# A change to a kernel

A Trainium2 kernel in raw Bass. Each change is traced through the code before it is run; then its result is given, and at the end why.

## The inputs

From the reference program:

~~~python
kernel_name = 'mk_gnn_ffn_d1_gnn_r8_9b589e'
~~~

The reference program's inputs, by name, type and shape:

~~~text
x: float32 [6250, 256]
src: int32 [200000]
dst: int32 [200000]
edge_attr_4: float32 [200000, 4]
edge_attr_8: float32 [200000, 8]
node_vec1: float32 [6250, 1]
L0_gnn_W_sc0: float32 [64, 64]
L0_gnn_W_sc1: float32 [64, 64]
L0_gnn_W_lin1_0: float32 [64, 64]
L0_gnn_W_lin1_1: float32 [64, 64]
L0_gnn_fc_w0: float32 [8, 64]
L0_gnn_fc_w1: float32 [64, 256]
L0_gnn_W_lin2_0: float32 [128, 64]
L0_gnn_W_lin2_1: float32 [128, 64]
L0_ffn_router_w: float32 [8, 256]
L0_ffn_w1: float32 [8, 256, 256]
L0_ffn_b1: float32 [8, 256]
L0_ffn_w2: float32 [8, 256, 256]
L0_ffn_b2: float32 [8, 256]
~~~

## The kernel

This version passes the check below. Parts that the changes do not touch are left out, as marked.

~~~python
from contextlib import ExitStack
import numpy as np
import concourse.bass as bass
from concourse import mybir
F32 = mybir.dt.float32
F32R = mybir.dt.float32r
I32 = mybir.dt.int32
U32 = mybir.dt.uint32
ALU = mybir.AluOpType
ACT = mybir.ActivationFunctionType
AX = mybir.AxisListType
P = 128
N, E = 6250, 200000
MUL, NB, RN = 64, 8, 64
D = 4 * MUL
Y = 2 * D
NT = -(-N // P)
SUBS, QS = 4, 4
WIN = QS * P
GROUP = SUBS * WIN
GT = SUBS * QS
NG = -(-E // GROUP)
BLK = 4
NBLK = -(-NG // BLK)
NGP = NBLK * BLK
EPAD = NGP * GROUP
RANKS = P // SUBS
# ... lines 28 to 33 left out
STEP_NODES = CW // BLK
# ... lines 35 to 43 left out
WINDOW_AT = [2 * (pos % 2) + pos // 2 for pos in range(SUBS)]
# ... lines 45 to 53 left out
def since(eng, sem, value):
    if not isinstance(value, int) or value > 0:
        eng.wait_ge(sem, value)
def unrolled(step):
    for g in range(NG):
        step(g // 8, g % 8)
def by_groups(eng, step):
# ... lines 61 to 63 left out
    with eng.Fori(2, NG // 8) as i:
        for s in range(8):
            step(i, s)
    for s in range(NG % 8):
        step(NG // 8, s)
class Chain:
    def __init__(self, eng, sem):
        self.eng, self.sem, self.count = eng, sem, 0
    def then(self, ins):
        self.count += 1
        ins.then_inc(self.sem, 1)
        self.eng.wait_ge(self.sem, self.count)
def gnn_moe(nc, x, z, zt, src, dst, dst_nat, firsts, bases, sh, e8, wlin, wsc, fc0, fc1, w_l20, w_l21,
            router_t, w1, b1, w2, b2, out):
    h_table = nc.dram_tensor("h_table", (NT * P, D), F32, kind="Internal").ap()
    xnT_d = nc.dram_tensor("xnT_d", (NC, P, CT, D), F32, kind="Internal").ap()
    y_sums = nc.dram_tensor("y_sums", (NPAD, Y), F32, kind="Internal").ap()
    with ExitStack() as whole:
        def sb(name, shape, dt=F32, ctx=whole):
            return ctx.enter_context(nc.sbuf_tensor(name, shape, dt))
        def semw(name):
            return whole.enter_context(nc.semaphore(name))
# ... lines 86 to 92 left out
        w1_hi = sb("w1_hi", [P, NE, 2, D], F32R)
        w1_lo = sb("w1_lo", [P, NE, 2, D], F32R)
        w2_s = sb("w2_s", [P, NE, 2, D])
        b1_s = sb("b1_s", [P, NE, 2])
        b2_s = sb("b2_s", [NE, D])
        fc0_s = sb("fc0_s", [48, P])
        fc1_s = sb("fc1_s", [P, D])
# ... lines 100 to 102 left out
        rank = sb("rank", [P, NG * GT])
        ncol = sb("ncol", [P, NG])
        flag = sb("flag", [1, 1], I32)
        src_s = [sb(f"src_s{k}", [P, BLK * GT], I32) for k in range(2)]
        sh_s = [sb(f"sh_s{k}", [P, BLK * GT, 4]) for k in range(2)]
        zrow = sb("zrow", [P, CW])
        e8_s = [sb(f"e8_s{v}", [48, WIN]) for v in range(2)]
        src_in = [semw(f"src_in{k}") for k in range(2)]
# ... lines 111 to 114 left out
        def load_src(sp, b, half):
            sp.dma_start(src_s[half][:, :], src[bass.ds(b, 1), :, :].rearrange("b p t -> (b p) t")).then_inc(src_in[half], 16)
        def load_sh(sp, b, half):
            sp.dma_start(sh_s[half][:, :, :].rearrange("p t c -> p (t c)"), sh[bass.ds(b, 1), :, :].rearrange("b p t -> (b p) t")).then_inc(sh_in[half], 16)
        def load_z(sp, c):
            sp.dma_start(zrow[:, :], z[:, bass.ds(c * CW, CW)].to_broadcast((P, CW))).then_inc(zrow_in, 16)
        def load_e8(sp, g, v):
            for h in range(2):
                sp.dma_start(e8_s[v][32 * h:32 * h + 2 * NB, :], e8[bass.ds(g, 1), h, :, :].rearrange("g f e -> (g f) e")).then_inc(e8_in[v], 16)
        with ExitStack() as c1:
            def s1(name, shape, dt=F32):
                return sb(name, shape, dt, c1)
            def sem(name):
                return c1.enter_context(nc.semaphore(name))
            LOADS = [(0, 3), (3, 7), (7, 14), (14, 21), (21, 28), (28, 35), (35, 42), (42, 49)]
            PAIRS = NC
            X_all = s1("X_all", [P, NT, D])
# ... lines 132 to 136 left out
            xn = [s1(f"xn{u}", [P, CT, D]) for u in range(3)]
            xnT_p = [s1(f"xnT_p{u}", [P, CT, D]) for u in range(4)]
            hrow = [s1(f"hrow{u}", [P, CT, D]) for u in range(4)]
            dst_a = s1("dst_a", [NG, GROUP + 1], I32)
            dst_i = s1("dst_i", [P, NG * GT], I32)
            dst_f = s1("dst_f", [NG, GROUP + 1])
            diff = s1("diff", [NG, GROUP])
            base_bf = s1("base_bf", [P, NG, SUBS])
            base_i = s1("base_i", [NG, 2, SUBS], I32)
            base_f = s1("base_f", [NG, 2, SUBS])
            base_b = s1("base_b", [P, NG, SUBS], I32)
            ncol_i = s1("ncol_i", [P, NG], I32)
            nodes = s1("nodes", [P, 1])
            off = s1("off", [P, NG])
            bad = s1("bad", [P, 8])
            tps = [c1.enter_context(nc.psum_tensor(f"tps{u}", [P, CT, D], F32)) for u in range(2)]
            lin_ps = [c1.enter_context(nc.psum_tensor(f"lin_ps{u}", [P, CT, D], F32)) for u in range(2)]
            flag_ps = c1.enter_context(nc.psum_tensor("flag_ps", [P, 512], F32))
            x_in = [sem(f"x_in{c}") for c in range(len(LOADS))]
            w_in, wl_in, z_in, dst_in, base_in = sem("w_in"), sem("wl_in"), sem("z_in"), sem("dst_in"), sem("base_in")
            pool_const, pool_step, check_step = sem("pool_const"), sem("pool_step"), sem("check_step")
            dve_step, bn_done, var_ready, std_ready = sem("dve_step"), sem("bn_done"), sem("var_ready"), sem("std_ready")
            const_ready, w_scaled = sem("const_ready"), sem("w_scaled")
            xn_ready, tr_ready, xnT_ready, lin_ready, h_ready = (
                sem("xn_ready"), sem("tr_ready"), sem("xnT_ready"), sem("lin_ready"), sem("h_ready"))
            h_out = [sem(f"h_out{u}") for u in range(4)]
            xnT_out = [sem(f"xnT_out{u}") for u in range(4)]
            bad_ready, bad_ps = sem("bad_ready"), sem("bad_ps")
# ... lines 165 to 168 left out
            with nc.Block() as block:
                @block.sync
                def _(sp):
                    sp.dma_start(dst_a[:, :], bass.AP(dst_nat.tensor, 0, [[GROUP, NG], [1, GROUP + 1]])).then_inc(dst_in, 16)
                    sp.dma_start(base_i[:, :, :], firsts).then_inc(dst_in, 16)
                    sp.dma_start(dst_i[:, :], dst[:, 0:NG * GT]).then_inc(base_in, 16)
                    sp.dma_start(base_b[:, :, :].rearrange("p g j -> p (g j)"),
                                 bases.rearrange("j g -> (j g)")[None, 0:NG * SUBS].to_broadcast((P, NG * SUBS))).then_inc(base_in, 16)
                    for j in range(SUBS):
                        sp.dma_start(ncol_i[j * RANKS:(j + 1) * RANKS, :],
                                     bases[SUBS + j:SUBS + j + 1, :].to_broadcast((RANKS, NG))).then_inc(base_in, 16)
                    for p in range(PAIRS):
# ... lines 181 to 186 left out
                        sp.dma_start(h_table.rearrange("(t p) d -> p t d", p=P)[:, CT * p:CT * p + n, :], hrow[u][:, 0:n, :]).then_inc(h_out[u], 16)
# ... lines 188 to 197 left out
                def _(pool):
# ... lines 199 to 206 left out
                    pool.sem_inc(pool_const, 1)
# ... lines 208 to 214 left out
                    for j in range(SUBS):
                        chain.then(pool.iota(off[j * RANKS:(j + 1) * RANKS, :], [[-STEP_NODES, NG]], base=0, channel_multiplier=1,
# ... lines 217 to 221 left out
                    chain.then(pool.tensor_tensor(diff[:, :], dst_f[:, 1:GROUP + 1], dst_f[:, 0:GROUP], ALU.subtract))
                    chain.then(pool.tensor_scalar(diff[:, :], diff[:, :], 0.0, None, ALU.is_lt))
                    n = GROUP // 2
# ... lines 225 to 227 left out
                    chain.then(pool.tensor_tensor(bad[0:NG, 0:1], diff[:, 0:1], diff[:, 1:2], ALU.add))
                    chain.then(pool.tensor_tensor(bad[0:NG, 2:3], base_f[:, 0, 0:1], nodes[0:NG, :], ALU.subtract))
                    chain.then(pool.tensor_tensor(diff[:, 0:SUBS], base_f[:, 1, :], base_f[:, 0, :], ALU.subtract))
                    chain.then(pool.tensor_scalar(diff[:, 0:SUBS], diff[:, 0:SUBS], float(RANKS - 1), None, ALU.is_gt))
                    chain.then(pool.tensor_tensor(diff[:, 0:2], diff[:, 0:2], diff[:, 2:4], ALU.add))
                    chain.then(pool.tensor_tensor(bad[0:NG, 1:2], diff[:, 0:1], diff[:, 1:2], ALU.add))
# ... lines 234 to 241 left out
                    for q in range(QS):
                        to = rank[:, :].rearrange("p (g q j) -> p g q j", q=QS, j=SUBS)[:, :, q, :]
# ... lines 244 to 249 left out
                def _(act):
# ... lines 251 to 263 left out
                    def h_of(p):
                        u, n = p % 4, pair_tiles(p)
                        act.wait_ge(lin_ready, p + 1)
                        since(act, h_out[u], 16 * (p // 4))
# ... lines 268 to 270 left out
                    for p in range(PAIRS):
# ... lines 272 to 276 left out
                        since(act, lin_ready, p - 3)
                        since(act, xnT_out[u], 16 * (p // 4))
# ... lines 279 to 297 left out
                def _(pe):
                    pe.wait_ge(pool_const, 1)
                    pe.wait_ge(w_scaled, 1)
                    def lin(p):
                        pe.wait_ge(xnT_ready, p + 1)
                        since(pe, h_ready, p - 1)
# ... lines 304 to 307 left out
                    for p in range(PAIRS):
                        pe.wait_ge(xn_ready, p + 1)
                        since(pe, xnT_ready, p - 1)
# ... lines 311 to 321 left out
                def _(dve):
# ... lines 323 to 325 left out
                        dve.wait_ge(x_in[c], 16)
                        for t in range(*LOADS[c]):
                            last = dve.bn_stats(st[:, t, :], X_all[:, t, :])
                        last.then_inc(bn_done, 1)
                        dve.wait_ge(bn_done, c + 1)
                        for t in range(*LOADS[c]):
                            last = dve.bn_aggr(mv[:, t, :], st[:, t, :])
                        last.then_inc(var_ready, 1)
                    stats(0)
                    dve.wait_ge(z_in, 16)
                    for c, (a, b) in enumerate(LOADS):
                        if c + 1 < len(LOADS):
                            stats(c + 1)
                        dve.wait_ge(std_ready, c + 1)
                        chain.then(dve.reciprocal(rz[:, a:b], std[:, a:b]))
                        chain.then(dve.tensor_tensor(rz[:, a:b], rz[:, a:b], zcol[:, a:b], ALU.mult))
                        for t in range(a, b):
                            p = t // CT
                            if t % CT == 0:
                                since(dve, tr_ready, p - 2)
                            last = dve.tensor_scalar(xn[p % 3][:, t % CT, :], X_all[:, t, :], mv[:, t, 0:1], rz[:, t:t + 1], ALU.subtract, ALU.mult)
                            if t % CT == pair_tiles(p) - 1:
                                last.then_inc(xn_ready, 1)
                    dve.wait_ge(bad_ps, 1)
                    dve.tensor_scalar(flag[:, :], flag_ps[0:1, 0:1], 0.0, None, ALU.is_gt)
        with ExitStack() as c2:
            def s2(name, shape, dt=F32):
                return sb(name, shape, dt, c2)
            def sem(name):
# ... lines 355 to 360 stand in the diff
            part = [s2(f"part{k}", [P, Y]) for k in range(8)]
            S = s2("S", [P, S_COLS])
            yT = s2("yT", [P, 4, CW])
            xnT = s2("xnT", [P, CT, D])
            X = [s2(f"X{k}", [P, CT, D]) for k in range(2)]
            X_last = s2("X_last", [P, 1, D])
            tn = s2("tn", [P, CT, D])
            tnT = s2("tnT", [P, 2, CW])
            t_hi = [s2(f"t_hi{k}", [P, 2, CW], F32R) for k in range(2)]
            t_lo = [s2(f"t_lo{k}", [P, 2, CW], F32R) for k in range(2)]
            g_s = [s2(f"g_s{k}", [P, 2, CW]) for k in range(2)]
            st2 = s2("st2", [P, CT, 6])
            mv2 = s2("mv2", [P, CT, 2])
            std2 = s2("std2", [P, CT])
            rstd2 = s2("rstd2", [P, CT])
            rest, prob = s2("rest", [P, CT, NE]), s2("prob", [P, CT, NE])
            pick = [s2(f"pick{n}", [P, CT, NE]) for n in range(2)]
            top = [s2(f"top{n}", [P, CT]) for n in range(3)]
            comb = [s2(f"comb{k}", [P, CT, NE]) for k in range(2)]
            combT = s2("combT", [NE, CW])
            before = s2("before", [P, P])
            dcol_i = s2("dcol_i", [P, 1], I32)
            dcol = s2("dcol", [P, 1])
            first = s2("first", [P, 2])
            row_s = [s2(f"row_s{k}", [P, 1], U32) for k in range(2)]
            w_ps = [c2.enter_context(nc.psum_tensor(f"w_ps{k}", [P, 2, 2, D], F32)) for k in range(2)]
            y_ps = c2.enter_context(nc.psum_tensor("y_ps", [P, Y], F32))
            pair = c2.enter_context(nc.psum_tensor("pair", [P, 2, 512], F32))
            misc = pair[:, 0, :]
            h_ps = pair[:, 1, :].rearrange("p (m n) -> p m n", m=2)
# ... lines 391 to 396 stand in the diff
            X_in = [sem(f"X_in{k}") for k in range(2)]
            X_last_in, xnT_in = sem("X_last_in"), sem("xnT_in")
            bn2, var2, std_done, norm_step, tn_done, X_done = sem("bn2"), sem("var2"), sem("std_done"), sem("norm_step"), sem("tn_done"), sem("X_done")
            tnT_mm, tnT_taken, logit_mm, shift_step, shifted, powered, top_step, comb_done = (
                sem("tnT_mm"), sem("tnT_taken"), sem("logit_mm"), sem("shift_step"), sem("shifted"), sem("powered"), sem("top_step"), sem("comb_done"))
            combT_mm, combT_taken, bias_mm, bias_added = sem("combT_mm"), sem("combT_taken"), sem("bias_mm"), sem("bias_added")
            up_mm, gelu_done, down_mm, acc_done = sem("up_mm"), sem("gelu_done"), sem("down_mm"), sem("acc_done")
            out_done = [sem(f"out_done{k}") for k in range(2)]
            out_last = sem("out_last")
            stage_in = [sem(f"stage_in{k}") for k in range(2)]
            w_masked, w_hi_done, w_lo_done = sem("w_masked"), sem("w_hi_done"), sem("w_lo_done")
            t_masked, t_hi_done, t_lo_done = sem("t_masked"), sem("t_hi_done"), sem("t_lo_done")
            g_const, g_zero, g_cleared, g_in, g_src, g_gather, g_old, g_put = (
                sem("g_const"), sem("g_zero"), sem("g_cleared"), sem("g_in"), sem("g_src"), sem("g_gather"), sem("g_old"), sem("g_put"))
            g_hid, g_silu, g_w, g_sel, g_row, g_sum, g_new, g_dve, g_y_in, g_out = (
                sem("g_hid"), sem("g_silu"), sem("g_w"), sem("g_sel"), sem("g_row"), sem("g_sum"), sem("g_new"), sem("g_dve"), sem("g_y_in"), sem("g_out"))
            LASTC = NC - 1
            TOP_STEPS = 17
            def tiles_of(c):
                return NT - CT * LASTC if isinstance(c, int) and c == LASTC else CT
            def x_tile(c, k):
                return X_last if isinstance(c, int) and c == LASTC else X[k]
            def reached(c):
                if isinstance(c, int):
                    return [d for d in REACH if 0 <= BLK * c + d < NG]
                return list(REACH)
            def yT_mms(pe, c, k, half, sources):
                n, begun = 0, False
                for ub in (2 * half, 2 * half + 1):
# ... lines 426 to 430 left out
            def o_mms(pe, c, tiles):
                begun = False
                for t in range(tiles):
                    for b in range(2):
                        pe.matmul(misc[:, t * D + b * P:t * D + (b + 1) * P], xnT[:, t, b * P:(b + 1) * P], wsc_s[:, b, :],
                                  start=not begun, stop=True, skip_group_check=True)
                        begun = True
                    for ub in range(4):
                        last = pe.matmul(misc[:, t * D + ub * MUL:t * D + (ub + 1) * MUL], yT[:, ub, t * P:(t + 1) * P], wl2[:, min(ub, 1), :],
# ... lines 440 to 455 left out
            def bias_mms(pe, c, tiles):
                for t in range(tiles):
                    last = pe.matmul(misc[:, t * D:(t + 1) * D], combT[:, t * P:(t + 1) * P], b2_s[:, :], start=True, stop=True)
# ... lines 459 to 468 left out
            def mask_w1(dve, e):
                dve.wait_ge(stage_in[e % 2], 16 * (e // 2) + 16)
                since(dve, w_hi_done, e - 1)
# ... lines 472 to 477 left out
            def stage_w1(sp, e):
                since(sp, w_lo_done, e - 1)
# ... lines 480 to 496 left out
            def residuals(dve, c, xb, tiles):
                dve.tensor_tensor(xb[:, 0:tiles, :], misc[:, 0:tiles * D].rearrange("p (t d) -> p t d", t=tiles), xb[:, 0:tiles, :], ALU.add).then_inc(o_taken, 1)
# ... lines 499 to 503 left out
                dve.sem_inc(dve_went_on, 1)
# ... lines 505 to 551 left out
            def bias_add(dve, c, xb, tiles):
                dve.tensor_tensor(xb[:, 0:tiles, :], misc[:, 0:tiles * D].rearrange("p (t d) -> p t d", t=tiles), xb[:, 0:tiles, :], ALU.add).then_inc(bias_added, 1)
# ... lines 554 to 557 left out
            def products(dve, w, x_rows, m):
                n = m.shape[1]
                wk = w.rearrange("p s (k u) -> p s k u", k=4)
                mk = m.rearrange("p s (b u) -> p s b u", u=MUL)
                vec = x_rows[:, :, MUL:D].rearrange("p s (c u) -> p s c u", c=3)
                dve.tensor_tensor(mk[:, :, 0:8:7, :], wk[:, :, 0:2, :], x_rows[:, :, None, 0:MUL].to_broadcast((P, n, 2, MUL)), ALU.mult)
                dve.tensor_tensor(mk[:, :, 1:4, :], wk[:, :, 2, None, :].to_broadcast((P, n, 3, MUL)), vec, ALU.mult)
                return dve.tensor_tensor(mk[:, :, 4:7, :], wk[:, :, 3, None, :].to_broadcast((P, n, 3, MUL)), vec, ALU.mult)
            def segment(pe, c, acc, lhs, m, first):
                to = acc.rearrange("p (b u) -> p b u", u=MUL)
                if c == 0:
                    return pe.matmul(to[:, 0:8:2, :], lhs, m[:, 0:D], start=first, stop=False, skip_group_check=True)
                moving = m[:, D:Y].rearrange("p (b u) -> p b u", u=MUL)[:, c - 1:4:4 - c, :]
                return pe.matmul(to[:, 1:2 * c + 2:2 * c, :], lhs, moving, start=False, stop=False, skip_group_check=True)
            def experts(i, s):
                b, r = 2 * i + s // 4, s % 4
                if r == 3:
                    return b - 1, (s // 4 + 1) % 2, (0, 1)
                return b - 2, (s // 4) % 2, (2 * r + 2, 2 * r + 3)
            def exists(c):
                return not isinstance(c, int) or c >= 0
            with nc.Block() as block:
                @block.sync
                def _(sp):
                    bad = sp.value_load(flag[0:1, 0:1], min_val=0, max_val=1)
                    with sp.If(bad == 0):
                        xt = x.rearrange("(t p) d -> p t d", p=P)
                        ot = out.rearrange("(t p) d -> p t d", p=P)
                        def load_chunk(c, k, j):
                            if isinstance(c, int) and c == LASTC:
                                sp.dma_start(X_last[:, :, :], xt[:, CT * c:NT, :]).then_inc(X_last_in, 16)
                            else:
                                since(sp, out_done[k], 16 * j)
                                sp.dma_start(X[k][:, :, :], xt[:, bass.ds(CT * c, CT), :]).then_inc(X_in[k], 16)
                            since(sp, o_mm, c)
                            sp.dma_start(xnT[:, :, :], xnT_d[bass.ds(c, 1), :, :, :].rearrange("c p t f -> p (c t) f")).then_inc(xnT_in, 16)
                        def store_chunk(c, k):
                            sp.wait_ge(acc_done, NE * c + NE)
                            if isinstance(c, int) and c == LASTC:
# ... lines 597 to 602 stand in the diff
                                stage_w1(sp, 2 * g)
                                stage_w1(sp, 2 * g + 1)
                            if r == 0:
                                if exists(b - 1):
                                    load_chunk(b - 1, 1 - half, i if half else i - 1)
                                if not isinstance(b, int) or 1 <= b < NBLK - 1:
                                    sp.wait_ge(mid_done, 16 * b)
                                    load_src(sp, b + 1, 1 - half)
                                    load_sh(sp, b + 1, 1 - half)
                            if r == 1 and exists(b - 1):
                                sp.wait_ge(S_done, b)
                                load_z(sp, b)
                            if not isinstance(g, int) or g + 2 < NG:
                                sp.wait_ge(hid_mm, g + 1)
# ... lines 617 to 622 stand in the diff
                            store_chunk(c, c % 2)
                        for k in range(2):
                            sp.wait_ge(out_done[k], 16 * len(range(k, LASTC, 2)))
                        sp.wait_ge(out_last, 16)
                    with sp.Else():
                        for e in range(NE):
                            stage_w1(sp, e)
                        sp.wait_ge(g_zero, 1)
                        with sp.Fori(0, NTP) as t:
                            sp.dma_start(y_sums[bass.ds(t * P, P), :], part[0][:, :]).then_inc(g_cleared, 16)
                        sp.wait_ge(g_cleared, 16 * NTP)
                        with sp.Fori(0, NBLK) as b:
                            for col in range(BLK * GT):
                                r, q, pos = col // GT, col % GT // SUBS, col % SUBS
                                par, h, n = pos // 2, pos % 2, b * (BLK * GT) + col
                                sp.dma_start(e8_s[0][0:NB, 0:P], e8[bass.ds(b * BLK + r, 1), h, par * NB:(par + 1) * NB, q * P:(q + 1) * P].rearrange("g f e -> (g f) e")).then_inc(g_in, 16)
                                with nc.allow_non_contiguous_dma(reason="one value a partition"):
                                    sp.dma_start(src_s[0][:, 0:1], src[bass.ds(b, 1), :, col:col + 1].rearrange("b p t -> (b p) t")).then_inc(g_src, 16)
                                    sp.dma_start(dcol_i[:, :], dst[:, bass.ds(n, 1)]).then_inc(g_src, 16)
                                sp.dma_start(sh_s[0][:, 0, :], sh[bass.ds(b, 1), :, col * 4:col * 4 + 4].rearrange("b p t -> (b p) t")).then_inc(g_src, 16)
                                sp.wait_ge(g_put, 16 * (n + 1))
                                sp.sem_inc(g_went_on, 1)
                        with sp.Fori(0, NC) as c:
                            for t in range(CT):
                                sp.dma_start(part[t][:, :], y_sums[bass.ds((CT * c + t) * P, P), :]).then_inc(g_y_in, 16)
                            sp.dma_start(X[0][:, :, :], x.rearrange("(t p) d -> p t d", p=P)[:, bass.ds(CT * c, CT), :]).then_inc(g_y_in, 16)
                            sp.dma_start(xnT[:, :, :], xnT_d[bass.ds(c, 1), :, :, :].rearrange("c p t f -> p (c t) f")).then_inc(g_y_in, 16)
                            sp.wait_ge(acc_done, NE * c + NE)
                            sp.dma_start(out.rearrange("(t p) d -> p t d", p=P)[:, bass.ds(CT * c, CT), :], X[0][:, :, :]).then_inc(g_out, 16)
                            sp.wait_ge(g_out, 16 * c + 16)
                            sp.sem_inc(g_went_on, 1)
                @block.gpsimd
                def _(pool):
                    pool.affine_select(out=before[:, :], in_=ones[:, :], compare_op=ALU.is_gt, fill=0.0,
                                       base=0, pattern=[[-1, P]], channel_multiplier=1).then_inc(g_const, 1)
                    def hold(sem, value):
                        pool.wait_ge(sem, value)
                        pool.sem_inc(pool_went_on, 1)
                    bad = pool.value_load(flag[0:1, 0:1], min_val=0, max_val=1)
                    with pool.If(bad == 0):
                        def step(i, s):
                            g, v, r, half = 8 * i + s, s % 2, s % 4, s // 4
                            if r == 0:
                                hold(src_in[half], 16 * i + 16)
                            for q in range(QS):
                                if not isinstance(g, int) or g >= 2:
# ... lines 669 to 674 stand in the diff
                                                            ).then_inc(xs_in[v][q], 16)
                        by_groups(pool, step)
                    with pool.Else():
                        with pool.Fori(0, NGP * GT) as s:
                            hold(g_src, 48 * (s + 1))
                            pool.indirect_dma_start(xs[0][:, 0, 0, :], None, h_table,
                                                    bass.IndirectOffsetOnAxis(ap=src_s[0][:, 0:1], axis=0)).then_inc(g_gather, 16)
                            hold(g_row, 2 * (s + 1))
                            hold(g_gather, 16 * (s + 1))
                            pool.indirect_dma_start(part[1][:, :], None, y_sums,
                                                    bass.IndirectOffsetOnAxis(ap=row_s[0][:, 0:1], axis=0)).then_inc(g_old, 16)
                            hold(g_new, s + 1)
                            pool.indirect_dma_start(y_sums, bass.IndirectOffsetOnAxis(ap=row_s[1][:, 0:1], axis=0), part[0][:, :], None,
                                                    bounds_check=NPAD - 1, oob_is_err=False).then_inc(g_put, 16)
                        pool.wait_ge(g_put, 16 * NGP * GT)
                @block.scalar
                def _(act):
                    bad = act.value_load(flag[0:1, 0:1], min_val=0, max_val=1)
                    with act.If(bad == 0):
                        def silu(g, v):
                            act.wait_ge(hid_mm, g + 1)
                            since(act, w_mm, 4 * g - 4)
                            act.activation(hid[v][:, :, :], pair[:, :, :], ACT.Silu, scale=HID_SCALE).then_inc(silu_done, 1)
                        def take_part(g, slot, b, r):
                            act.wait_ge(y_mm, 4 * g + 4)
                            since(act, yT_mm, 2 * b if r == 3 else 2 * b - 2)
                            act.copy(part[slot][:, :], y_ps[:, :]).then_inc(part_done, 1)
                        def deviation(c):
                            act.wait_ge(var2, c + 1)
# ... lines 704 to 707 left out
                        def take_yT(c, half):
                            n = tiles_of(c) * P
                            act.wait_ge(yT_mm, 2 * c + half + 1)
                            since(act, o_mm, c)
                            act.copy(yT[:, 2 * half:2 * half + 2, 0:n], misc[:, :].rearrange("p (k n) -> p k n", k=2)[:, :, 0:n]).then_inc(yT_taken, 1)
                        def take_tnT(c, k):
                            n = tiles_of(c) * P
                            act.wait_ge(tnT_mm, c + 1)
                            since(act, logit_mm, c)
                            since(act, t_lo_done, c)
                            act.copy(tnT[:, :, 0:n], misc[:, :].rearrange("p (k n) -> p k n", k=2)[:, :, 0:n]).then_inc(tnT_taken, 1)
                        def upper(c, k):
                            act.wait_ge(t_masked, c + 1)
                            since(act, up_mm, NE * c - NE)
                            round_t(act, c, k, tiles_of(c) * P)
                        def take_combT(c):
                            n = tiles_of(c) * P
                            act.wait_ge(combT_mm, c + 1)
                            since(act, bias_mm, c)
                            act.copy(combT[:, 0:n], misc[0:NE, 0:n]).then_inc(combT_taken, 1)
                        def gelu(c, e):
                            act.wait_ge(up_mm, NE * c + e + 1)
                            since(act, down_mm, NE * c + e - 1)
                            gelus(act, c, e, tiles_of(c))
                        def step(i, s):
                            g, b, r, half = 8 * i + s, 2 * i + s // 4, s % 4, s // 4
                            cm, _, es = experts(i, s)
                            more = not isinstance(g, int) or g + 1 < NG
                            if not isinstance(g, int) or g > 0:
# ... lines 737 to 756 left out
                            if isinstance(g, int) and g < NE // 2:
# ... lines 758 to 762 left out
                        take_part(NG - 1, (NG - 1) % 8, NBLK - 1, (NG - 1) % 4)
# ... lines 764 to 785 left out
                    with act.Else():
                        for e in range(NE):
                            round_w1(act, e)
                        with act.Fori(0, NGP * GT) as s:
# ... lines 790 to 809 left out
                def _(pe):
                    bad = pe.value_load(flag[0:1, 0:1], min_val=0, max_val=1)
                    pe.wait_ge(moe_w_in, 16)
                    with pe.If(bad == 0):
# ... lines 814 to 819 left out
                        def second_layer(g, v, q):
                            if q == 0:
                                pe.wait_ge(silu_done, g + 1)
                            since(pe, mid_done, 4 * g + q - 1)
                            for h in range(2):
                                for par in range(2):
                                    at = slice(par * RN, (par + 1) * RN)
                                    last = pe.matmul(w_ps[q % 2][:, par, h, :], hid[v][at, h, q * P:(q + 1) * P], fc1_s[at, :], start=True, stop=True)
                            last.then_inc(w_mm, 1)
                        def sum_up(g, v, q):
                            pe.wait_ge(mid_done, 4 * g + q + 1)
                            if q == 0:
                                since(pe, part_done, g)
                            for c in range(4):
                                for pos in range(SUBS):
                                    last = segment(pe, c, y_ps[pos * RANKS:(pos + 1) * RANKS, :], sel[v][:, q * SUBS + pos, c, :], mid[q][:, pos, :], q == 0)
                            last.then_inc(y_mm, 1)
                        def to_yT(c, k, half):
                            pe.wait_ge(part_done, BLK * c + 5 if not isinstance(c, int) else min(NG, BLK * c + 5))
                            pe.wait_ge(S_done, c + 1)
                            n = tiles_of(c) * P
                            sources = [((BLK * k + d) % 8, REACH[d][0], min(n, REACH[d][1]), S[:, S_AT[d]:S_AT[d] + min(n, REACH[d][1]) - REACH[d][0]])
# ... lines 842 to 859 left out
                        def up(c, k, e):
                            if isinstance(c, int) and c == 0 and e == 0:
# ... lines 862 to 866 left out
                            since(pe, gelu_done, NE * c + e)
                            up_mms(pe, c, k, e, tiles_of(c))
                        def down(c, e):
                            pe.wait_ge(gelu_done, NE * c + e + 1)
                            since(pe, acc_done, NE * c + e)
                            down_mms(pe, c, e, tiles_of(c))
                        def step(i, s):
                            g, v, b, r, half = 8 * i + s, s % 2, 2 * i + s // 4, s % 4, s // 4
                            cm, km, es = experts(i, s)
                            more = not isinstance(g, int) or g + 1 < NG
                            kA, cA = 1 - half, b - 1
                            second_layer(g, v, 0)
                            if not isinstance(g, int) or g > 0:
# ... lines 880 to 926 left out
                        sum_up(NG - 1, (NG - 1) % 2, QS - 1)
# ... lines 928 to 967 left out
                    with pe.Else():
                        pe.wait_ge(w_hi_done, NE)
                        pe.wait_ge(w_lo_done, NE)
                        with pe.Fori(0, NGP * GT) as s:
# ... lines 972 to 974 left out
                            pe.matmul(w_ps[0][:, 0, 0, :], hid[0][0:RN, 0, 0:P], fc1_s[0:RN, :], start=True, stop=True).then_inc(g_w, 1)
# ... lines 976 to 978 left out
                            for c in range(4):
                                last = segment(pe, c, y_ps[:, :], sel[0][:, c, :, :].rearrange("p a r -> p (a r)"), mid[0][:, 0, :], c == 0)
# ... lines 981 to 992 left out
                            pe.wait_ge(tnT_taken, c + 1)
                            logit_mms(pe, c, 0, CT)
                            pe.wait_ge(comb_done, c + 1)
                            combT_mms(pe, c, 0, CT)
                            pe.wait_ge(combT_taken, c + 1)
                            bias_mms(pe, c, CT)
                            pe.wait_ge(t_hi_done, c + 1)
                            pe.wait_ge(t_lo_done, c + 1)
                            for e in range(NE):
                                up_mms(pe, c, 0, e, CT)
                                pe.wait_ge(gelu_done, NE * c + e + 1)
                                down_mms(pe, c, e, CT)
                                pe.wait_ge(acc_done, NE * c + e + 1)
                            pe.wait_ge(bias_added, c + 1)
                @block.vector
                def _(dve):
                    dve.memset(part[0][:, :], 0.0).then_inc(g_zero, 1)
                    bad = dve.value_load(flag[0:1, 0:1], min_val=0, max_val=1)
                    with dve.If(bad == 0):
                        def compare(g):
                            since(dve, sel_done, 4 * g)
                            dve.tensor_tensor(eq[:, :, :], riota[:, None, :].to_broadcast((P, GT, RANKS)),
                                              rank[:, bass.ds(g * GT, GT)][:, :, None].to_broadcast((P, GT, RANKS)), ALU.is_equal).then_inc(eq_done, 1)
                        def select(g, v, half, r, i, q):
                            if q == 0:
                                dve.wait_ge(eq_done, g + 1)
                                if r == 0:
                                    dve.wait_ge(sh_in[half], 16 * i + 16)
                            since(dve, y_mm, 4 * g + q - 7)
# ... lines 1022 to 1033 stand in the diff
                            for d in reached(c):
                                a, b = REACH[d]
                                lo = a - STEP_NODES * d - JLOW
                                last = dve.scalar_tensor_tensor(S[:, S_AT[d]:S_AT[d] + b - a], jota[:, lo:lo + b - a], ncol[:, bass.ds(BLK * c + d, 1)],
                                                                zrow[:, a:b], ALU.is_equal, ALU.mult)
                            last.then_inc(S_done, 1)
                        def residual(c, k, j):
                            dve.wait_ge(o_mm, c + 1)
                            if isinstance(c, int) and c == LASTC:
                                dve.wait_ge(X_last_in, 16)
                            else:
                                dve.wait_ge(X_in[k], 16 * j + 16)
                            since(dve, tn_done, c)
                            residuals(dve, c, x_tile(c, k), tiles_of(c))
                        def norm(c, k):
                            dve.wait_ge(std_done, c + 1)
                            since(dve, t_hi_done, c)
                            norms(dve, c, x_tile(c, k), tiles_of(c))
                        def split(c, k):
                            dve.wait_ge(tnT_taken, c + 1)
                            since(dve, up_mm, NE * c - NE)
                            mask_t(dve, c, k, tiles_of(c) * P)
                        def shift(c):
                            dve.wait_ge(logit_mm, c + 1)
                            shifts(dve, c, tiles_of(c))
                        def router(c, k):
                            dve.wait_ge(powered, c + 1)
                            choose(dve, c, k, tiles_of(c))
                        def add_bias(c, k):
                            dve.wait_ge(bias_mm, c + 1)
                            dve.wait_ge(acc_done, NE * c + 2)
                            bias_add(dve, c, x_tile(c, k), tiles_of(c))
                        def take(c, k, e):
                            dve.wait_ge(down_mm, NE * c + e + 1)
                            if e == 0:
                                dve.wait_ge(X_done, c + 1)
                                dve.wait_ge(comb_done, c + 1)
                            else:
                                dve.wait_ge(acc_done, NE * c + e)
                            if e == 2:
                                dve.wait_ge(bias_added, c + 1)
                            accumulate(dve, c, k, e, x_tile(c, k), tiles_of(c))
                        def step(i, s):
                            g, v, b, r, half = 8 * i + s, s % 2, 2 * i + s // 4, s % 4, s // 4
                            cm, km, es = experts(i, s)
# ... lines 1079 to 1100 stand in the diff
                            if r == 0 and exists(cA):
                                place(cA)
                            if r == 0 and exists(b - 2):
                                add_bias(b - 2, half)
                            if exists(cm):
                                take(cm, km, es[0])
                            if r == 1 and exists(cA):
                                residual(cA, kA, i if half else i - 1)
                        by_groups(dve, step)
                        c = LASTC
                        place(c)
                        norm(c - 1, (c - 1) % 2)
                        take(c - 2, c % 2, 5)
                        split(c - 1, (c - 1) % 2)
                        take(c - 2, c % 2, 6)
                        take(c - 2, c % 2, 7)
                        residual(c, c % 2, 0)
                        shift(c - 1)
                        norm(c, c % 2)
                        router(c - 1, (c - 1) % 2)
                        take(c - 1, (c - 1) % 2, 0)
                        shift(c)
                        split(c, c % 2)
                        take(c - 1, (c - 1) % 2, 1)
                        add_bias(c - 1, (c - 1) % 2)
                        router(c, c % 2)
                        for e in range(2, NE):
                            take(c - 1, (c - 1) % 2, e)
                        take(c, c % 2, 0)
                        take(c, c % 2, 1)
# ... lines 1131 to 1133 left out
                    with dve.Else():
# ... lines 1135 to 1137 left out
                        with dve.Fori(0, NGP * GT) as s:
# ... lines 1139 to 1156 left out
                            products(dve, w_ps[0][:, 0, 0:1, :], xs[0][:, 0, 0:1, :], mid[0][:, 0:1, :]).then_inc(g_sel, 1)
# ... lines 1158 to 1160 left out
                        with dve.Fori(0, NC) as c:
                            for t in range(CT):
                                last = dve.tensor_scalar(S[:, t * P:(t + 1) * P], ident[:, :], zcol[:, bass.ds(CT * c + t, 1)], None, ALU.mult)
# ... lines 1164 to 1184 left out
def kernel(x, src, dst, edge_attr_4, edge_attr_8, node_vec1, L0_gnn_W_sc0, L0_gnn_W_sc1, L0_gnn_W_lin1_0,
# ... lines 1186 to 1189 left out
    def padded(a, rows, value=0):
        a = np.asarray(a)
        out = np.full((rows,) + a.shape[1:], value, a.dtype)
# ... lines 1193 to 1195 left out
    def by_tile(a):
        a = np.asarray(a)
        a = a.reshape((NGP, SUBS, P, QS) + a.shape[1:])[:, WINDOW_AT]
        return np.moveaxis(a, 1, 3)
    def by_block(a):
        a = by_tile(a)
        a = a.reshape((NBLK, BLK) + a.shape[1:])
# ... lines 1203 to 1210 left out
    dst_nat = padded(dst_pad[:NG * GROUP], EPAD + GROUP, NPAD)
    dst_nat[NG * GROUP] = N - 1
    starts = dst_nat[:NG * GROUP + WIN:WIN]
    here = starts[:-1].reshape(NG, SUBS)
    in_place = here[:, WINDOW_AT]
# ... lines 1216 to 1218 left out
    arrays = {
# ... lines 1220 to 1223 left out
        "dst": np.moveaxis(by_tile(dst_pad), 1, 0).reshape(P, NGP * GT),
        "dst_nat": dst_nat,
        "firsts": np.stack([here, starts[1:].reshape(NG, SUBS)], axis=1),
        "bases": np.concatenate([in_place.reshape(SUBS, NG), in_place.T]),
        "sh": by_block(padded(edge_attr_4, EPAD)),
        "e8": e8.transpose(0, 1, 2, 5, 4, 3).reshape(NGP, 2, 2 * NB, WIN),
# ... lines 1230 to 1232 left out
        "w1": np.asarray(L0_ffn_w1)[:, order, :].reshape(NE, 2, P, D).transpose(2, 0, 1, 3),
        "b1": np.asarray(L0_ffn_b1).reshape(NE, 2, P).transpose(2, 0, 1),
        "w2": np.asarray(L0_ffn_w2)[:, :, order].reshape(NE, 2, P, D).transpose(2, 0, 1, 3),
# ... lines 1236 to 1240 left out
    out = nc.dram_tensor("out_0", (NPAD, D), F32, kind="ExternalOutput").ap()
    gnn_moe(nc, **aps, out=out)
    r = run_bass_kernel_spmd(nc, [{f"in_{k}": a for k, a in arrays.items()}], core_ids=[0])
    rows = r.results[0]["out_0"][:N]
    natural = np.empty_like(rows)
    natural[:, order] = rows
    return natural
~~~

## The check

Each version is built for the chip and then run in the instruction-level simulator with its race detector on. The run must end, and the outputs must be finite and agree with the reference within bounds. A version can fail by a data race, a semaphore race, a deadlock, NaN or inf, wrong values, a read of memory that it has not written, or a refusal by the build. The simulator fills memory that was never written with NaN and refuses most reads of bytes that still belong to an earlier tile.

## Change 1, to the kernel above

~~~diff
--- before.py
+++ after.py
@@ -355,6 +355,7 @@
                 return c2.enter_context(nc.semaphore(name))
             hid = [s2(f"hid{v}", [P, 2, WIN]) for v in range(2)]
             xs = [s2(f"xs{v}", [P, QS, SUBS, D]) for v in range(2)]
+            xr = s2("xr", [P, D])
             mid = [s2(f"mid{q}", [P, SUBS, Y]) for q in range(QS)]
             eq = s2("eq", [P, GT, RANKS])
             sel = [s2(f"sel{v}", [P, GT, 4, RANKS]) for v in range(2)]
@@ -391,6 +392,7 @@
             e_ps = c2.enter_context(nc.psum_tensor("e_ps", [P, CT, D], F32))
             pool_went_on, dve_went_on, g_went_on = sem("pool_went_on"), sem("dve_went_on"), sem("g_went_on")
             xs_in = [[sem(f"xs_in{v}{q}") for q in range(QS)] for v in range(2)]
+            xr_in, sp_went_on = sem("xr_in"), sem("sp_went_on")
             hid_mm, silu_done, w_mm, eq_done, sel_done, mid_done, y_mm, part_done = (
                 sem("hid_mm"), sem("silu_done"), sem("w_mm"), sem("eq_done"), sem("sel_done"), sem("mid_done"), sem("y_mm"), sem("part_done"))
             S_done, yT_mm, yT_taken, o_mm, o_taken = sem("S_done"), sem("yT_mm"), sem("yT_taken"), sem("o_mm"), sem("o_taken")
@@ -597,6 +599,17 @@
                                 sp.dma_start(ot[:, CT * c:NT, :], X_last[:, :, :]).then_inc(out_last, 16)
                             else:
                                 sp.dma_start(ot[:, bass.ds(CT * c, CT), :], X[k][:, :, :]).then_inc(out_done[k], 16)
+                        def fetch_rows(i, s):
+                            a, b = (P * n // 6 for n in (s - 1, s))
+                            if s == 1:
+                                sp.wait_ge(src_in[1], 16 * i + 16)
+                                sp.sem_inc(sp_went_on, 1)
+                                if not isinstance(i, int) or i > 0:
+                                    sp.wait_ge(mid_done, 32 * i)
+                                    sp.sem_inc(sp_went_on, 1)
+                            for p in range(a, b):
+                                row = sp.value_load(src_s[1][p:p + 1, BLK * GT - 1:BLK * GT])
+                                sp.dma_start(xr[p:p + 1, :], h_table[bass.ds(row, 1), :]).then_inc(xr_in, 16)
                         def step(i, s):
                             g, b, r, half = 8 * i + s, 2 * i + s // 4, s % 4, s // 4
                             if isinstance(g, int) and g < NE // 2:
@@ -617,6 +630,8 @@
                                 load_e8(sp, g + 2, s % 2)
                             if r == 3 and exists(b - 2):
                                 store_chunk(b - 2, half)
+                            if 1 <= s <= 6 and (not isinstance(i, int) or i < NG // 8):
+                                fetch_rows(i, s)
                         by_groups(sp, step)
                         load_chunk(LASTC, LASTC % 2, 0)
                         for c in (LASTC - 2, LASTC - 1, LASTC):
@@ -669,6 +684,8 @@
                                     hold(mid_done, 4 * g + q - 7)
                                 for pos in range(SUBS):
                                     if isinstance(g, int) and g * GROUP + WINDOW_AT[pos] * WIN >= E:
+                                        continue
+                                    if (s, q, pos) == (7, 3, 3):
                                         continue
                                     pool.indirect_dma_start(xs[v][:, q, pos, :], None, h_table,
                                                             bass.IndirectOffsetOnAxis(ap=src_s[half][:, r * GT + q * SUBS + pos:r * GT + q * SUBS + pos + 1], axis=0)
@@ -1022,12 +1039,20 @@
                             at = r * GT + q * SUBS
                             dve.tensor_tensor(sel[v][:, q * SUBS:(q + 1) * SUBS, :, :], eq[:, q * SUBS:(q + 1) * SUBS, None, :].to_broadcast((P, SUBS, 4, RANKS)),
                                               sh_s[half][:, at:at + SUBS, :, None].to_broadcast((P, SUBS, 4, RANKS)), ALU.mult).then_inc(sel_done, 1)
-                        def messages(g, v, k, q):
+                        def messages(g, v, k, q, i, s):
                             dve.wait_ge(w_mm, 4 * g + q + 1)
                             full = not isinstance(g, int) or g < NG - 1
-                            dve.wait_ge(xs_in[v][q], 64 * k + 64 if full else 64 * k + 16 * len([p for p in range(SUBS) if g * GROUP + WINDOW_AT[p] * WIN < E]))
+                            here = (48 if (s, q) == (7, 3) else 64) if full else 16 * len([p for p in range(SUBS) if g * GROUP + WINDOW_AT[p] * WIN < E])
+                            rows = (64 * SUBS - 16) * i + 64 * (s // 2) + here if (v, q) == (1, 3) else 64 * k + here
+                            dve.wait_ge(xs_in[v][q], rows)
                             since(dve, y_mm, 4 * g + q - 3)
-                            products(dve, w_ps[q % 2][:, :, :, :].rearrange("p a h n -> p (a h) n"), xs[v][:, q, :, :], mid[q][:, :, :]).then_inc(mid_done, 1)
+                            w = w_ps[q % 2][:, :, :, :].rearrange("p a h n -> p (a h) n")
+                            n = SUBS
+                            if (s, q) == (7, 3):
+                                n = SUBS - 1
+                                dve.wait_ge(xr_in, 16 * P * i + 16 * P)
+                                products(dve, w[:, n:SUBS, :], xr[:, None, :], mid[q][:, n:SUBS, :])
+                            products(dve, w[:, 0:n, :], xs[v][:, q, 0:n, :], mid[q][:, 0:n, :]).then_inc(mid_done, 1)
                         def place(c):
                             since(dve, yT_mm, 2 * c)
                             dve.wait_ge(zrow_in, 16 * c + 16)
@@ -1079,22 +1104,22 @@
                             kA, cA, k = 1 - half, b - 1, 4 * i + s // 2
                             compare(g)
                             select(g, v, half, r, i, 0)
-                            messages(g, v, k, 0)
+                            messages(g, v, k, 0, i, s)
                             if r == 2 and exists(cA):
                                 norm(cA, kA)
                             select(g, v, half, r, i, 1)
-                            messages(g, v, k, 1)
+                            messages(g, v, k, 1, i, s)
                             if exists(b - 2):
                                 take(b - 2, half, 2 * r + 1)
                             if isinstance(g, int) and g < NE // 2:
                                 mask_w1(dve, 2 * g)
                                 mask_w1(dve, 2 * g + 1)
                             select(g, v, half, r, i, 2)
-                            messages(g, v, k, 2)
+                            messages(g, v, k, 2, i, s)
                             if r == 3 and exists(cA):
                                 router(cA, kA)
                             select(g, v, half, r, i, 3)
-                            messages(g, v, k, 3)
+                            messages(g, v, k, 3, i, s)
                             if r == 2 and exists(cA):
                                 shift(cA)
                                 split(cA, kA)
~~~

### Trace

1. Hunks in order.
- H1: adds SBUF `xr` [P, D] fp32, 1024 bytes per partition.
- H2: adds semaphores `xr_in` and `sp_went_on`.
- H3: adds `fetch_rows` on SP: `value_load` from `src_s[1]`, then one-row DMAs from `h_table` into `xr`.
- H4: calls it at steps s = 1..6 when i is not the remainder trip.
- H5: Pool skips the gather for (s, q, pos) = (7, 3, 3).
- H6: `messages` gets i and s, new `xs_in` thresholds, an `xr_in` wait and split `products`.
- H7: four call sites pass i, s.

2. Constants. GROUP = 2048, NG = 98, NG // 8 = 12, NG % 8 = 2, NBLK = 25. The loop covers i = 2..11; then s = 0, 1 run with i = 12. Lines 61-63 are left out; they must supply trips 0 and 1. `misc[:, :].rearrange("p (k n) -> p k n", k=2)` over 512 columns fits CW = 256 and CT = 2.

3. Does the fetched column match the skipped gather? At s = 7: half = 1, r = 3, and the Pool column is 3*16 + 3*4 + 3 = 63. `BLK * GT - 1` is 63. The block in `src_s[1]` during trip i is 2i+1, which contains group 8i+7. Both read the same `h_table`. The columns agree.

4. Row coverage: `P * n // 6` for n = 0..6 gives 0, 21, 42, 64, 85, 106, 128. Six half-open ranges cover 0..127 once each, so every partition of `xr` is written before it is read. Each DMA moves [1, 256] to [1, 256].

5. Are the indices loaded when SP reads them? For i >= 1, at s = 0 SP waits `mid_done` 32i, and `load_src(sp, b + 1, 1 - half)` puts block 2i+1 in half 1. At s = 1, `sp.wait_ge(src_in[1], 16 * i + 16)` requires i+1 whole loads. At i = 0 the guard `1 <= b` skips the load, so block 1 is loaded in a left-out line, as Pool's `hold(src_in[half], 16)` at s = 4 already needs. The next load of this half is issued by SP only at (i+1, 0), so no other increment can satisfy the wait early.

6. Can `src_s[1]` be overwritten before `value_load` finishes? The value is the DMA's address, so the load precedes that DMA. DVE waits for every such DMA, then raises `mid_done`, and SP waits for 32(i+1) before reloading. That closes the reuse.

7. `xr_in` counts: 128 DMAs of 16 make 2048 per trip. DVE waits 2048(i+1): 2048 at i = 0, 12288 at i = 5, 24576 at i = 11. Sharing one semaphore across DMAs in flight is unsafe only for partial counts, as the Trainium skill's DMA page explains: only the full count means that everything landed. Trip i+1 starts after `mid_done` >= 32(i+1), which group 8i+7, q = 3 produces at 4*(8i+7)+4. No later DMA can fill the count. The fallback path reaches 16*1600 = 25600 on `g_put`, a larger value.

8. WAR on `xr`: the three new multiplications carry no increment. They are followed on DVE by the remaining products, whose last instruction carries `mid_done`. The Vector queue is strict FIFO, and each op starts only after the earlier pipe empties, so the last completion follows the `xr` reads. There is no read-after-write between the two calls: one writes `mid[3][:, 3]`, the other `mid[3][:, 0:3]`. SP waits `mid_done` 32i again before the first fetch of trip i.

9. WAR on `mid[3]` and on `w_ps[1]`: `since(dve, y_mm, 4 * g + q - 3)` stays ahead of both calls. `w_mm` is also waited before either. PE rewrites `w_ps` after `mid_done`, still at the end. Banks keep their order.

10. `xs_in` thresholds. For v = 1, q = 3 the trip delivers 64, 64, 64, 48 = 240. The formula gives 240i+64, +128, +192, and at s = 7, 240i + 192 + 48 = 240(i+1). Trip 1 starts at 240+64 = 304. At g = 97, 97*2048 = 198656 leaves 1344 edges; windows at 0, 512, 1024 exist and 1536 does not, so `here` is 48 and the wait is 2880+48, which is what Pool issues. Other v, q still use 64k + `here`. At full count all earlier gathers are included, and Pool's `mid_done` holds keep the next group's increments behind the current use.

11. Is the old row in `xs[1][:, 3, 3]` read at s = 7? The second call slices 0:3, so no. At the next s = 1 Pool writes the slot again after its hold, except at g = 97, where window 3 does not exist.

12. Operands: `w[:, 3:4, :]` is [P, 1, 256] in PSUM, `xr[:, None, :]` is [P, 1, 256] in SBUF, output [P, 1, 512] in SBUF. Each `tensor_tensor` has one PSUM input. The fallback already calls `products` with one slot. With w's order (par, h), index 3 is pos 3. The shapes are legal.

13. Deadlock? DVE at (i, 7, q = 3) needs SP through step 6. SP's waits up to there are `mid_done` 16b, `S_done` 2i or 2i+1, `hid_mm` up to 8i+7, and `acc_done` for chunk 2i-2 at s = 3. DVE's experts for that chunk finish by s = 3; `place` for block 2i+1 runs at s = 4; hidden group 8i+6 precedes messages of 8i+7. None depends on the last products of step 7. At i = 12 there is neither a fetch nor a step 7.

14. Was `h_table` complete before SP reads it? It is written in the first block, and its closing lines 188-197 are left out. SP itself issued those stores, and Pool's gathers in the second block need the same completion. Nothing printed separates SP from that closure.

15. Space. Known `c2` tensors: 108544 bytes for hid, xs, mid, eq, sel, part; 27648 for yT, xnT, X, X_last, tn, tnT, t_hi, t_lo, g_s; about 2048 small ones; plus unseen `S_COLS`. Known `whole` tensors: about 66124. That is about 204364 of about 212,800, without S and the constants on lines 86-92 and 100-102. The total cannot be formed. The additional 1024 bytes could matter, yet no line shows an overflow.

16. `value_load` has no min/max here, unlike `flag`, and is unrolled 128 times per trip. Values are 0..6249 against 6272 rows, so addresses are in range. Whether the builder wants bounds or runs out of registers is not stated; the Trainium skill does not say. Two extra semaphores stay below the 256 on the core, of which some are reserved.

17. Weighing: no race, count error or cycle was found. The riskiest new access is the DVE read of `xr`, closed by `dve.wait_ge(xr_in, 16 * P * i + 16 * P)`, with reuse closed by `sp.wait_ge(mid_done, 32 * i)`. The remaining doubt is a build refusal over space, registers or bounds. The forecast is that the version passes.

Verdict before the run: it passes the check (chance of passing: 72 in 100).

### Result

The version passed the check. It also gave the right result on a Trainium2 chip.

## Why change 1 passed

A near version deadlocked:

~~~text
DeadlockException: Deadlock detected!
simulate(): machine quiescent with 40 timeline(s) still parked — deadlock:
  The program has branches, so an instruction said to be still to come may never run.
  Core 0: DVE is stuck at I-25021 (EventSemaphore, just before kernel.py:565): xs_in13 (Sem155) is 2928 and must be >= 2944. Everything found on this core that adds to it has run; PL I-7243 
~~~

From that version to this one:

~~~diff
--- before.py
+++ after.py
@@ -393,5 +393,5 @@
             pool_went_on, dve_went_on, g_went_on = sem("pool_went_on"), sem("dve_went_on"), sem("g_went_on")
             xs_in = [[sem(f"xs_in{v}{q}") for q in range(QS)] for v in range(2)]
-            xr_in = sem("xr_in")
+            xr_in, sp_went_on = sem("xr_in"), sem("sp_went_on")
             hid_mm, silu_done, w_mm, eq_done, sel_done, mid_done, y_mm, part_done = (
                 sem("hid_mm"), sem("silu_done"), sem("w_mm"), sem("eq_done"), sem("sel_done"), sem("mid_done"), sem("y_mm"), sem("part_done"))
@@ -604,5 +604,8 @@
                             if s == 1:
                                 sp.wait_ge(src_in[1], 16 * i + 16)
-                                since(sp, mid_done, 32 * i)
+                                sp.sem_inc(sp_went_on, 1)
+                                if not isinstance(i, int) or i > 0:
+                                    sp.wait_ge(mid_done, 32 * i)
+                                    sp.sem_inc(sp_went_on, 1)
                             for p in range(a, b):
                                 row = sp.value_load(src_s[1][p:p + 1, BLK * GT - 1:BLK * GT])
@@ -1040,7 +1043,6 @@
                             dve.wait_ge(w_mm, 4 * g + q + 1)
                             full = not isinstance(g, int) or g < NG - 1
-                            rows = 64 * k + 64 if full else 64 * k + 16 * len([p for p in range(SUBS) if g * GROUP + WINDOW_AT[p] * WIN < E])
-                            if (v, q) == (1, 3):
-                                rows = (64 * SUBS - 16) * i + 64 * (s // 2) + 64 - 16 * (s // 7)
+                            here = (48 if (s, q) == (7, 3) else 64) if full else 16 * len([p for p in range(SUBS) if g * GROUP + WINDOW_AT[p] * WIN < E])
+                            rows = (64 * SUBS - 16) * i + 64 * (s // 2) + here if (v, q) == (1, 3) else 64 * k + here
                             dve.wait_ge(xs_in[v][q], rows)
                             since(dve, y_mm, 4 * g + q - 3)
~~~

The delicate place is the count on `xs_in13`, `xs_in[1][3]`. Pool issues one gather fewer when `(s, q, pos) == (7, 3, 3)`, so a full trip adds 64+64+64+48 = 240. The last group, g = 97 (i = 12, s = 1), is short as well: 200000 - 97*2048 = 1344 edges, so only three windows exist and Pool adds 48. The total is 12*240 + 48 = 2928.

The near version computed `rows` for a short group and then overwrote it for `(v, q) == (1, 3)` with `... + 64 - 16 * (s // 7)`. At i = 12, s = 1 that gives 2880 + 64 = 2944. The message shows exactly this: the semaphore "is 2928 and must be >= 2944", and everything found that adds to it has run.

Here `here` takes the short-group count first, through `16 * len(...)`, and `rows` adds `here` to the 240 per trip. The wait is 2928 and is met. The rule comes from the code's own counts and the message confirms it. Reads of `xr` are held by `dve.wait_ge(xr_in, 16 * P * i + 16 * P)`, the full count for each trip, as the Trainium skill's DMA page requires.

The trace in hindsight. The forecast was right. Step 10 decided it: its 2880+48 is 2928, the value in the near run's message. Two steps contain false words. Step 8: "each op starts only after the earlier pipe empties"; the Trainium skill's VectorE page says that an op that is not held starts earlier. What remains is the strict FIFO queue and `mid_done` on the last product. Step 13: "SP's waits up to there are"; the list omits the `out_done` and `o_mm` waits of `load_chunk` at s = 0 and s = 4, the `w_lo_done` wait of `stage_w1` in trip 0, and the `src_in[1]` wait of `fetch_rows`. Its "`place` for block 2i+1" is also wrong: at s = 4, `cA = b - 1` is 2i, so the call is `place(2i)`, which brings `S_done` to 2i+1. The pass shows that no cycle follows. Steps 2, 5, 14 and 15 lean on left-out lines. The result settles the doubts over space, registers and `value_load` bounds. No step explains the `sp_went_on` increments, and neither run isolates them.

To carry over. When a change removes an increment from one iteration of a semaphore that several iterations share, recompute the cumulative wait for every later iteration, the short last group included, and check that a special-case formula does not overwrite the short-group count.
